# A change to a kernel

A Trainium2 kernel in raw Bass. Each change is traced through the code before it is run; then its result is given, and at the end why.

## The inputs

From the reference program:

~~~python
kernel_name = 'mk_flamingo_gated_d1_seqx_r2_73ea10'
~~~

The reference program's inputs, by name, type and shape:

~~~text
x: float32 [4, 1024, 512]
ctx_2048: float32 [4, 1024, 1024]
mask_BxS2_fk1: float32 [4, 1024]
g_xattn: float32 [1]
g_ffn: float32 [1]
L0_xattn_W_src: float32 [1024, 1024]
L0_xattn_b_src: float32 [1024]
L0_xattn_W_tgt: float32 [512, 512]
L0_xattn_b_tgt: float32 [512]
L0_xattn_W_out: float32 [512, 1024]
L0_xattn_b_out: float32 [512]
L0_ffn_w1: float32 [2048, 512]
L0_ffn_conv_w: float32 [2048, 1, 3]
L0_ffn_conv_b: float32 [2048]
L0_ffn_w2: float32 [512, 2048]
~~~

## The kernel

This version passes the check below. Parts that the changes do not touch are left out, as marked.

~~~python
from contextlib import ExitStack
import concourse.bass as bass
from concourse import mybir
F32 = mybir.dt.float32
F32R = mybir.dt.float32r
BF16 = mybir.dt.bfloat16
ALU = mybir.AluOpType
ACT = mybir.ActivationFunctionType
AX = mybir.AxisListType
P = 128
B, S, D, SRC = 4, 1024, 512, 1024
H, HD = 8, 64
HID = 2048
NT = S // P
KD, KS, KH = D // P, SRC // P, HID // P
CH = 512
NCH = B * S // CH
CT = CH // P
PAIRS = H // 2
MAGIC = 12582912.0
MASKED = -(2.0 ** 120)
# ... lines 22 to 27 stand in the diff
    qd = nc.dram_tensor("q_split", (B * PAIRS, 2, P, S), F32).ap()
# ... lines 29 to 31 left out
    x2_d = nc.dram_tensor("x2", (B * S, D), F32).ap()
    xi_d = nc.dram_tensor("x_int", (B * S, D), BF16).ap()
    w1q_d = nc.dram_tensor("w1_ternary", (D, HID), BF16).ap()
    w2q_d = nc.dram_tensor("w2_ternary", (HID, D), BF16).ap()
    with ExitStack() as ctx:
        used = {"at": 16512}
        def sb(name, shape, dt):
            size = 2 if dt == BF16 else 4
            for n in shape[1:]:
                size *= n
            t = nc.alloc_sbuf_tensor_at(name, shape, dt, offset=used["at"])
            used["at"] += (size + 31) // 32 * 32
            return t
        def sem(name):
            return ctx.enter_context(nc.semaphore(name))
        ps = ctx.enter_context(nc.psum_tensor("ps", [P, 8, 512], F32))
        ident = sb("ident", [P, P], F32)
        identb = sb("identb", [P, P], BF16)
        sumid = sb("sumid", [P, HD], F32)
        ones = sb("ones", [P, P], F32)
# ... lines 52 to 60 left out
        convw = sb("convw", [P, KH, 3], F32)
        convb = sb("convb", [P, KH], F32)
# ... lines 63 to 76 left out
        TOP_AB = used["at"]
# ... lines 78 to 96 left out
        CHL = used["at"]
# ... lines 98 to 107 left out
        w1q = sb("w1q", [P, KD, HID], BF16)
        w2q = sb("w2q", [P, KH, D], BF16)
        TOP_W = used["at"]
        SLOT = 4 * KS * CH
        VV = CHL + 4 * KD * CH
# ... lines 113 to 134 left out
        XN = used["at"]
# ... lines 136 to 158 left out
        used["at"] = XN + 4 * NT * D + 8 * S
        mt0 = sb("mt0", [16, 2, P], F32R)
        used["at"] = XN + 4 * NT * D + 8 * S + 4 * CH
        junk1 = sb("junk1", [P, 2, CH], BF16)
        D_SMALL = XN + 4 * NT * D + 8 * S
        used["at"] = TOP_W
        hT = sb("hT", [P, NT, HID], F32)
        xi = sb("xi", [P, NT, D], BF16)
# ... lines 167 to 186 stand in the diff
        assert used["at"] <= PERSIST
        used["at"] = D_SMALL
        hmax = sb("hmax", [P, KH, NT], F32)
# ... lines 190 to 198 stand in the diff
        act_wabs = sem("act_wabs")
# ... lines 200 to 203 left out
        sp_xa = [[sem(f"sp_xa{i}_{j}") for j in range(CT)] for i in range(2)]
# ... lines 205 to 254 left out
        dve_free5 = sem("dve_free5")
        dve_nm = sem("dve_nm")
        dve_inv = sem("dve_inv")
        dve_un = sem("dve_un")
# ... lines 259 to 264 left out
        pe_pv = sem("pe_pv")
# ... lines 266 to 273 stand in the diff
        dve_ln = sem("dve_ln")
        act_ln = sem("act_ln")
        dve_d = sem("dve_d")
        act_d = sem("act_d")
        pe_xt = sem("pe_xt")
        pe_row = sem("pe_row")
        pe_h = sem("pe_h")
        pool_tap = sem("pool_tap")
        pe_ct = sem("pe_ct")
        pe_ht = sem("pe_ht")
        pe_o = sem("pe_o")
# ... lines 285 to 294 left out
        A_DVE_N = n
        A_ACT = {name: i + 1 for i, name in enumerate([f"qh{m}" for m in range(PAIRS)])}
        A_ACT_N = len(A_ACT)
# ... lines 298 to 304 left out
        B_DVE_N = n
        B_ACT = {name: i + 1 for i, name in enumerate([f"kh{m}" for m in range(PAIRS)]
                                                      + [f"vh{j}" for j in range(CT)])}
        B_ACT_N = len(B_ACT)
        NG, UNITS, LEAD = B * PAIRS, 16 * B * PAIRS, 22
# ... lines 310 to 316 left out
        use4, use5, inv = {}, {}, {}
# ... lines 318 to 322 left out
        for s in range(MACROS):
# ... lines 324 to 334 left out
            for b, i in YS.get(s, ()):
                use5["y", b, i] = len(use5)
# ... lines 337 to 340 left out
        K_PART = 10
# ... lines 342 to 349 stand in the diff
            of_both = (0, dve_free4, use4["a", n]), (1, dve_free5, use5["b", n])
# ... lines 351 to 353 left out
        def counts(names):
            return {name: i + 1 for i, name in enumerate(names)}, len(names)
        LC_DVE, LC_DVE_N = counts([f"stat{i}" for i in range(NT)] + [f"aggr{i}" for i in range(NT)] + ["rstd", "neg", "nmr"]
                                  + [f"am{i}" for i in range(NT)] + ["amc", "rec", "asc", "adq"])
        LC_ACT, LC_ACT_N = counts(["std"] + [f"n{i}" for i in range(NT)]
                                  + [f"{w}{i - (w == 'c')}" for i in range(NT + 1) for w in ("r", "c")
                                     if not (w == "r" and i == NT) and not (w == "c" and i == 0)])
        LN_DVE, LN_DVE_N = counts([f"stat{i}" for i in range(NT)] + [f"aggr{i}" for i in range(NT)] + ["rstd"]
                                  + [f"ln{i}" for i in range(NT)] + [f"am{i}" for i in range(NT)]
# ... lines 363 to 379 stand in the diff
        w2q_flat = w2q_d.rearrange("(r a) c -> r (a c)", a=2)
        splits = []
        for src, hi, lo in ((wtT, wqh, wql), (woT[0:D, :], wo1h, wo1l)):
            v = src.rearrange("(k p) o -> p k o", p=P)
            for k in (0, 2):
                splits.append((v[:, k:k + 2, :], hi[:, k:k + 2, :], lo[:, k:k + 2, :]))
        for k in range(KS):
            splits.append((wsT[k * P:(k + 1) * P, :], wsh[:, k, :], wsl[:, k, :]))
# ... lines 388 to 391 left out
        N_FAST = 4
# ... lines 393 to 403 left out
        def _(sp):
# ... lines 405 to 449 left out
            nxt = [N_FAST]
# ... lines 451 to 568 left out
            def load_xi(b):
                sp.wait_ge(sp_xi_out, 16 * (b + 1))
                sp.dma_start(xi[:], xi_d[b * S:(b + 1) * S, :].rearrange("(j p) d -> p j d", p=P)).then_inc(sp_xi_in, 16)
# ... lines 572 to 604 left out
                    sp.dma_start(xi_d[(b - 1) * S:b * S, :].rearrange("(j p) d -> p j d", p=P), xic[:]).then_inc(sp_xi_out, 16)
# ... lines 606 to 627 stand in the diff
                _, hi, lo = splits[i]
# ... lines 629 to 641 left out
            for blk in range(2 * NG):
                for j in range(1, NT if blk < LAST else NT // 2):
# ... lines 644 to 648 left out
                    else:
# ... lines 650 to 671 stand in the diff
# ... lines 672 to 675 left out
                act.activation(pr[:, u % NP, :], ps[:, 2 * (u % 2):2 * (u % 2) + 2, :].rearrange("p a t -> p (a t)"), ACT.Exp,
                               bias=mcol[:, (u // 64) * NT + j:(u // 64) * NT + j + 1], scale=1.0 / HD ** 0.5).then_inc(act_p, 1)
            def upper(blk):
                b, m, t = blk // 8, blk % 8 // 2, blk % 2
                act.wait_ge(dve_un, blk + 1)
                if b:
                    act.wait_ge(pe_y, 8 * (b - 1) + 4 * t + 4)
                act.activation(uh[:, m, t * CH:(t + 1) * CH], un[:, blk % 2, :], ACT.Copy).then_inc(act_uh, 1)
# ... lines 684 to 686 left out
            def layer_norm(b, k):
                an, dn = b * LC_ACT_N, b * LC_DVE_N
# ... lines 689 to 691 left out
                if 12 <= k < 12 + NT:
                    i = k - 12
                    act.wait_ge(dve_lc, dn + LC_DVE["nmr"])
                    act.activation(lnx[:, i, :], bx[:, i, :], ACT.Identity, bias=nmr[:, i:i + 1],
                                   scale=rs2[:, 1, i:i + 1]).then_inc(act_lc, 1)
# ... lines 697 to 723 left out
        def _(act):
# ... lines 725 to 785 left out
            def b_chunk(b, half, last):
# ... lines 787 to 789 left out
                for m in range(PAIRS):
                    act.wait_ge(dve_b, c * B_DVE_N + B_DVE[f"k{m}"])
                    act.wait_ge(sp_k_out[m % 2], c * 64 + 32 * (m // 2) + 32)
                    act.activation(kqh[:, m % 2, :], kq[:, m % 2, :], ACT.Copy).then_inc(act_b, 1)
                for j in range(CT):
                    act.wait_ge(dve_b, c * B_DVE_N + B_DVE[f"v{j}"])
                    act.wait_ge(sp_v_out[j % 2], c * 32 + 16 * (j // 2) + 16)
                    act.activation(vst[:, j % 2, :], vf[:], ACT.Copy, scale=maskc[:, ds(c * CT + j, 1)]).then_inc(act_b, 1)
# ... lines 798 to 806 left out
            with act.Fori(0, B - 1) as b:
                for half in range(2):
                    b_chunk(b, half, False)
# ... lines 810 to 875 stand in the diff
            def done(name):
                dve.wait_ge(dve_ln, LN_DVE[name])
            def stats(i0):
                for i in range(i0, i0 + 4):
                    ln_stat(dve, b, i)
            def aggregate():
                for i in range(NT):
                    done(f"stat{i}")
                    dve.sem_inc(dve_tick, 1)
                    dve.bn_aggr(mv2[:, i, :], st2[:, i, :]).then_inc(dve_ln, 1)
            def normal():
                dve.wait_ge(act_std2, 1)
                dve.reciprocal(rs2[:, 1, :], rs2[:, 0, :]).then_inc(dve_ln, 1)
                done("rstd")
                for i in range(NT):
                    dve.tensor_scalar(xn[:, i, :], xn[:, i, :], mv2[:, i, 0:1], rs2[:, 1, i:i + 1], ALU.subtract, ALU.mult).then_inc(dve_ln, 1)
            def maxes(i0):
                for i in range(i0, i0 + 4):
                    done(f"ln{i}")
                    dve.tensor_reduce(amax[:, i:i + 1], xn[:, i, :], AX.X, ALU.max, apply_absolute_value=True).then_inc(dve_ln, 1)
            def scales():
                done(f"am{NT - 1}")
                dve.tensor_scalar(amax[:], amax[:], 1e-5, None, ALU.max).then_inc(dve_ln, 1)
                done("amc")
                dve.reciprocal(asc[:], amax[:]).then_inc(dve_ln, 1)
                done("rec")
                dve.tensor_scalar(asc[:], asc[:], 127.0, None, ALU.mult).then_inc(dve_ln, 1)
                dve.tensor_scalar(adq[:, b, :], amax[:], deq1, None, ALU.mult).then_inc(dve_ln, 1)
# ... lines 904 to 909 stand in the diff
                    dve.tensor_scalar(xi[:, i, :], xn[:, i, :], MAGIC, None, ALU.subtract).then_inc(dve_ln, 1)
            return [lambda: stats(0), lambda: stats(4), aggregate, normal, lambda: maxes(0),
                    lambda: (maxes(4), scales()), lambda: integers(0), lambda: integers(4)]
        def dve_tops(dve, n):
# ... lines 914 to 919 left out
            for e, free, use in heads(n):
                dve.wait_ge(pe_mx, n + 1)
                c = (8 * e + i) * 2 + kk
                dve.tensor_tensor_reduce(out=(junk1 if n < LEAD and n % 2 else junk)[:, e, :], in0=ps[:, first_bank(n) + e, :], in1=mbias[:, b % 2, kk * CH:(kk + 1) * CH], scale=-1.0,
                                         scalar=3.0e38, op0=ALU.add, op1=ALU.min, accum_out=nmv[:, c:c + 1]).then_inc(free, 1)
# ... lines 925 to 942 left out
        def c_dve(dve):
# ... lines 944 to 968 left out
            def layer_norm(b, k):
                dn = b * LC_DVE_N
                def done(name):
                    dve.wait_ge(dve_lc, dn + LC_DVE[name])
# ... lines 973 to 997 left out
            for s in range(MACROS - 1):
# ... lines 999 to 1013 left out
                if s == 123:
                    dve.wait_ge(pe_pv, 16 * (NG - 1))
                    dve_diagonal(dve, 0)
# ... lines 1017 to 1022 left out
# ... lines 1023 to 1033 stand in the diff
            dve.memset(eps, LN_EPS).then_inc(dve_const, 1)
# ... lines 1035 to 1056 left out
            def a_chunk(b, slot, first, last):
                c = b * 2 + slot
                dn, an = c * A_DVE_N, c * A_ACT_N
# ... lines 1060 to 1085 left out
                def turned_low(p):
                    j = fill_order(1 - slot)[p]
                    cols = turned(1 - slot, j)
# ... lines 1089 to 1128 left out
            def b_chunk(b, half, last):
                c = b * 2 + half
                dn, an = c * B_DVE_N, c * B_ACT_N
# ... lines 1132 to 1176 left out
            def last_chunk():
                dn, an = (NCH - 1) * B_DVE_N, (NCH - 1) * B_ACT_N
# ... lines 1179 to 1183 left out
                for m in range(PAIRS):
# ... lines 1185 to 1193 left out
                    dve.wait_ge(act_b, an + B_ACT[f"kh{m}"])
                    dve.wait_ge(dve_b, dn + B_DVE[f"k{m}"])
                    dve.tensor_tensor(kql[:, m % 2, :], kq[:, m % 2, :], kqh[:, m % 2, :].bitcast(F32), ALU.subtract).then_inc(dve_b, 1)
                for j in range(CT):
# ... lines 1198 to 1203 left out
                    if j:
                        dve.wait_ge(act_b, an + B_ACT[f"vh{j - 1}"])
                    dve.tensor_tensor(vf[:], ps[:, 4 + j, :], bv[:], ALU.add).then_inc(dve_b, 1)
                    dve_tops(dve, V_UNITS[j, KS])
                    if j % 2 == 0:
# ... lines 1209 to 1270 stand in the diff
                    between(k)
# ... lines 1272 to 1274 left out
                last = pe.matmul(acc, ll, rh, start=False, stop=k == n - 1)
# ... lines 1276 to 1283 stand in the diff
                pe.wait_ge(dve_ln, LN_DVE[f"xi{2 * u + 1}"])
            elif u == 0:
                pe.wait_ge(sp_xi_in, 16 * (b + 1))
            if u < 2:
                pe.wait_ge(act_ln, b * LN_ACT_N + LN_ACT["row"])
            else:
# ... lines 1290 to 1296 stand in the diff
            g, i, kk = n // 16, n % 16 // 2, n % 2
# ... lines 1298 to 1301 left out
            elif n - K_PART in (0, 1):
                pe.wait_ge(dve_b, (NCH - 1) * B_DVE_N + B_DVE[f"k{2 * (n - K_PART) + 1}"])
            if 2 <= n < LEAD:
                pe.wait_ge(dve_free4, use4["t", 0] + 1 if n == 16 else use4["a", n - 2] + 1)
                pe.wait_ge(dve_free5, use5["b", n - 2] + 1)
# ... lines 1307 to 1316 left out
        def c_pe(pe):
# ... lines 1318 to 1393 left out
            ln_turn(pe, 0, 2)
            ln_turn(pe, 0, 3)
            project(B - 1, 1)
            pe.wait_ge(sp_w1, 16)
            pe.wait_ge(act_ln, LN_ACT_N)
            pe_first(pe, 0, 0)
            project(B - 1, 2)
# ... lines 1401 to 1413 stand in the diff
        def _(pe):
            def turn(c):
                pe.wait_ge(dve_af, c * AF_DVE_N + AF_DVE_N)
                for k in range(KD):
                    for j in range(CT):
                        last = pe.transpose(ps[:, k, j * P:(j + 1) * P], lna[:, j, k * P:(k + 1) * P], ident[:])
# ... lines 1420 to 1485 left out
            def last_chunk():
# ... lines 1487 to 1496 left out
                for j in range(CT):
                    pe.wait_ge(dve_free4, use4["a", K_PART - 2 + j // 2] + 1)
                    pe.wait_ge(dve_free5, use5["b", K_PART - 2 + j // 2] + 1)
# ... lines 1500 to 1505 left out
                             lambda k: (wsh[:, k, D:2 * D], wsl[:, k, D:2 * D]), KS, between).then_inc(pe_bv, 1)
# ... lines 1507 to 1566 stand in the diff
    import numpy as np
# ... lines 1568 to 1571 left out
    def cols(v):
# ... lines 1573 to 1597 left out
    for name in _INS:
        v = np.ascontiguousarray(arrays[name])
        feed[f"in_{name}"] = v
        args.append(nc.dram_tensor(f"in_{name}", v.shape, mybir.dt.from_np(v.dtype), kind="ExternalInput").ap())
# ... lines 1602 to 1605 left out
~~~

## The check

Each version is built for the chip and then run in the instruction-level simulator with its race detector on. The run must end, and the outputs must be finite and agree with the reference within bounds. A version can fail by a data race, a semaphore race, a deadlock, NaN or inf, wrong values, a read of memory that it has not written, or a refusal by the build. The simulator fills memory that was never written with NaN and refuses most reads of bytes that still belong to an earlier tile. The race detector takes semaphore waits and drains, with what follows from them, as order. Queue order serves between TensorE's matmuls and transposes, except in the row-tile case below; on another engine it does not order a compute instruction's write after an earlier compute instruction's read, whatever the distance. It also counts as data races, when nothing orders them, two engines on one PSUM bank and 32-partition quadrant, reads included; two matmuls from different row tiles of one tiling mode into one bank and quadrant; and two Pool instructions in which different Q7 cores both read or both write the same 16 partitions, the cores being counted from each operand's start partition. A wait on an engine's compute instruction covers its earlier compute instructions. Most reads of SBUF or PSUM bytes last written under another tensor's name are refused, padding included.

## Change 1, to the kernel above

~~~diff
--- before.py
+++ after.py
@@ -22,6 +22,7 @@
 LN_EPS = 1e-5
 ds = bass.ds
 NP = 6
+RING = 4
 def flamingo_gated_block(nc, x, ctxT, mask, mask_cols, g_x, g_f, wsT, bk_cols, b_v, wtT, bq_cols, woT, b_out,
                          w1T, conv_w, conv_b, w2T, ident_d, sum_d, ones_d, out):
     kd = nc.dram_tensor("k_split", (B * PAIRS, 2, P, S), F32).ap()
@@ -167,20 +168,22 @@
         DIAG = used["at"]
         diag = sb("diag", [P, NT, P], F32)
         assert used["at"] <= TOP_AB + SLOT
-        used["at"] = DIAG - 2 * NT * D
+        used["at"] = TOP_AB + SLOT
         h_third = sb("h_third", [P, S], F32)
         last_tap = [sb("last_tap0", [P, S], F32), sb("last_tap1", [P, S], F32)]
-        used["at"] = TOP_AB + SLOT
-        assert used["at"] <= CHL
-        used["at"] = CHL
-        xiT = sb("xiT", [P, KD, S], BF16)
-        used["at"] = VV
+        row = [None, sb("row1", [P, S], F32)]
+        assert used["at"] == CHL
+        xiT = [sb("xiT0", [P, KD, S], BF16)]
+        assert used["at"] == VV
         h_first = sb("h_first", [P, 2, S], F32)
         h = [h_first[:, 0], h_first[:, 1], h_third[:]]
-        used["at"] = CHL + SLOT
-        x2 = sb("x2t", [P, NT, D], F32)
-        used["at"] = XN
+        assert used["at"] == CHL + SLOT
+        x2 = sb("x2t", [P, RING, D], F32)
         xn = sb("xn", [P, NT, D], F32)
+        xiT.append(sb("xiT1", [P, KD, S], BF16))
+        assert used["at"] == XN + 4 * NT * D
+        row[0] = sb("row0", [P, S], F32)
+        assert used["at"] <= XN + 4 * NT * D + 8 * S
         used["at"] = WO2
         hi8 = sb("hi8", [P, 2, HID], BF16)
         hq = sb("hq", [P, 2, KH, P], BF16)
@@ -190,9 +193,6 @@
         hm = sb("hm", [P, NT], F32)
         hsc = sb("hsc", [P, NT], F32)
         hdq = sb("hdq", [P, NT], F32)
-        used["at"] = XN + 4 * NT * D
-        row = sb("row", [P, S], F32)
-        assert used["at"] <= XN + 4 * NT * D + 8 * S + 3 * 2048
         sp_gates = sem("sp_gates")
         sp_const = sem("sp_const")
         sp_ident = sem("sp_ident")
@@ -266,8 +266,8 @@
         pe_z = sem("pe_z")
         pe_y = sem("pe_y")
         sp_xn_in = sem("sp_xn_in")
-        sp_x2_in = sem("sp_x2_in")
-        sp_out = sem("sp_out")
+        sp_x2_in = [sem(f"sp_x2_in{i}") for i in range(RING)]
+        sp_out = [sem(f"sp_out{i}") for i in range(RING)]
         sp_tick = sem("sp_tick")
         dve_tick = sem("dve_tick")
         pool_tick = sem("pool_tick")
@@ -342,8 +342,20 @@
         K_UNITS = {(m, part): 3 * m + part - 2 for m in range(PAIRS) for part in range(3) if m or part == 2}
         V_UNITS = {(0, 3): 10, (0, 6): 11, (0, 8): 12, (1, 3): 13, (1, 6): 14, (1, 8): 15,
                    (2, 5): 16, (2, 7): 17, (2, 8): 18, (3, 3): 19, (3, 6): 20, (3, 8): 21}
-        def pair(j):
-            return ps[:, 2 * (j % 3):2 * (j % 3) + 2, :].rearrange("p a t -> p (a t)")
+        PAIR = [[j % 3 for j in range(KH)]]
+        for b in range(1, B):
+            first_three = PAIR[b - 1][KH - 3:]
+            PAIR.append([first_three[j] if j < 3 else first_three[(j - 4) % 3] for j in range(KH)])
+        def pair(b, j):
+            return ps[:, 2 * PAIR[b][j]:2 * PAIR[b][j] + 2, :].rearrange("p a t -> p (a t)")
+        def out_bank(b, i):
+            return 2 * PAIR[b][KH - 3] + i % 2
+        def turned_bank(b, i):
+            return 2 * PAIR[b][KH - 2] if i % 2 else 6
+        def norm_bank(b):
+            return 2 if b == 0 else 6 if b == 1 else 2 * PAIR[b - 2][KH - 1]
+        def tile(b, j):
+            return (b * KH + j) % 3
         def y_bank(b, i):
             return 4 if b == B - 1 and i % 2 else 5
         def heads(n):
@@ -363,17 +375,44 @@
                                   + ["amc", "rec", "asc", "adq"]
                                   + [f"{w}{i}" for i in range(NT) for w in ("xr", "xi")])
         LN_ACT, LN_ACT_N = counts(["row"] + [f"xT{i}" for i in range(NT // 2)])
-        D_DVE, D_DVE_N = counts(["g0", "g1"]
-                                + [f"{w}{j + 2 * (w == 'g') - 2 * (w == 'hmax')}" for j in range(KH) for w in ("c0", "hmax", "g")
-                                   if not (w == "g" and j + 2 >= KH) and not (w == "hmax" and j < 2)]
-                                + [f"hmax{KH - 2}", f"hmax{KH - 1}", "hm", "hmc", "hrec", "hsc", "hdq"]
-                                + ["sc0a", "sc0", "sc1", "sc2"] + [f"{w}{i + 3 * (w == 'sc')}" for i in range(NT) for w in ("sc", "o")
-                                                           if not (w == "sc" and i + 3 >= NT)])
-        D_ACT, D_ACT_N = counts(["c1_0", "c2_0", "c1_1", "c2_1"]
-                                + [f"{w}{j + 2 * (w != 'silu')}" for j in range(KH) for w in ("c1_", "c2_", "silu")
-                                   if not (w != "silu" and j + 2 >= KH)]
-                                + ["sub0a", "sub0", "hTa0"] + [f"{w}{i + (w == 'sub')}" for i in range(NT) for w in ("sub", "hT")
-                                                               if not (w == "sub" and i == NT - 1)])
+        names = ["g0_0", "g0_1"]
+        for b in range(B):
+            for j in range(KH):
+                if b == 0 or j >= 3:
+                    names.append(f"c{b}_{j}")
+                if j >= 2:
+                    names.append(f"hmax{b}_{j - 2}")
+                if j + 2 >= KH and b + 1 < B:
+                    names.append(f"g{b + 1}_{j + 2 - KH}")
+                elif j + 2 < KH and (b == 0 or j + 2 >= 4):
+                    names.append(f"g{b}_{j + 2}")
+            names += [f"hmax{b}_{KH - 2}"] + ([f"c{b + 1}_0", f"g{b + 1}_2"] if b + 1 < B else []) + [f"hmax{b}_{KH - 1}"]
+            names += [f"{w}{b}" for w in ("hm", "hmc", "hrec", "hsc", "hdq")]
+            names += [f"sc{b}_0a", f"sc{b}_0", f"sc{b}_1"] + ([f"c{b + 1}_1"] if b + 1 < B else [])
+            names += [f"sc{b}_2"] + ([f"c{b + 1}_2"] if b + 1 < B else [])
+            for i in range(NT):
+                if i + 3 < NT:
+                    names.append(f"sc{b}_{i + 3}")
+                if i == NT - 1 and b + 1 < B:
+                    names.append(f"g{b + 1}_3")
+                names.append(f"o{b}_{i}")
+        D_DVE, _ = counts(names)
+        names = ["t0_0", "u0_0", "t0_1", "u0_1"]
+        for b in range(B):
+            for j in range(KH):
+                if j + 2 >= KH and b + 1 < B:
+                    names += [f"t{b + 1}_{j + 2 - KH}", f"u{b + 1}_{j + 2 - KH}"]
+                elif j + 2 < KH and (b == 0 or j + 2 >= 3):
+                    names += [f"t{b}_{j + 2}", f"u{b}_{j + 2}"]
+                names.append(f"silu{b}_{j}")
+            if b + 1 < B:
+                names += [f"t{b + 1}_2", f"u{b + 1}_2"]
+            names += [f"sub{b}_0a", f"sub{b}_0", f"hT{b}_0a"]
+            for i in range(NT):
+                if i + 1 < NT:
+                    names.append(f"sub{b}_{i + 1}")
+                names.append(f"hT{b}_{i}")
+        D_ACT, _ = counts(names)
         w1_flat = w1T.rearrange("d (a c) -> (d a) c", c=1024)
         w2_flat = w2T.rearrange("(r a) c -> r (a c)", a=2)
         w1q_flat = w1q_d.rearrange("d (a c) -> (d a) c", c=1024)
@@ -606,22 +645,25 @@
             sp.dma_start(w1q[:], w1q_d.rearrange("(k p) o -> p k o", p=P)).then_inc(sp_w1, 16)
             sp.wait_ge(sp_xi_out, 16 * (B - 1))
             sp.dma_start(w2q[:], w2q_d.rearrange("(k p) o -> p k o", p=P)).then_inc(sp_w2, 16)
+            sp.wait_ge(pe_xt, NT // 2)
+            load_xi(1)
             store_x2(B - 1)
             sp.wait_ge(sp_x2_out, 16 * B)
-            def load_x2(b):
-                sp.dma_start(x2[:], x2_d[b * S:(b + 1) * S, :].rearrange("(j p) d -> p j d", p=P)).then_inc(sp_x2_in, 16)
-            load_x2(0)
+            def load_x2(n):
+                sp.dma_start(x2[:, n % RING, :], x2_d[n * P:(n + 1) * P, :]).then_inc(sp_x2_in[n % RING], 16)
+            for n in range(RING):
+                load_x2(n)
             load_xn(B - 1)
-            for b in range(B):
-                if b + 1 < B - 1:
-                    sp.wait_ge(pe_ct, (b + 1) * KH)
-                    sp.wait_ge(pool_tap, (b + 1) * KH)
-                    load_xi(b + 1)
-                sp.wait_ge(dve_d, (b + 1) * D_DVE_N)
-                sp.dma_start(out[b * S:(b + 1) * S, :].rearrange("(j p) d -> p j d", p=P), x2[:]).then_inc(sp_out, 16)
-                sp.wait_ge(sp_out, 16 * (b + 1))
-                if b + 1 < B:
-                    load_x2(b + 1)
+            sp.wait_ge(pe_xt, 2 * (NT // 2))
+            load_xi(2)
+            for n in range(B * NT):
+                sp.wait_ge(dve_d, D_DVE[f"o{n // NT}_{n % NT}"])
+                sp.dma_start(out[n * P:(n + 1) * P, :], x2[:, n % RING, :]).then_inc(sp_out[n % RING], 16)
+                if 1 <= n <= B * NT - RING:
+                    sp.wait_ge(sp_out[(n - 1) % RING], 16 * ((n - 1) // RING + 1))
+                    load_x2(n - 1 + RING)
+            for i in range(RING):
+                sp.wait_ge(sp_out[i], 16 * (B * NT // RING))
         @block.gpsimd
         def _(pool):
             for i in range(N_FAST, N_SPLIT):
@@ -650,22 +692,22 @@
                         pool.wait_ge(pool_acc, 7 * blk + j - 1)
                         first = acc[:, blk % 2, :]
                     nc.gpsimd.tensor_tensor(acc[:, blk % 2, :], first, pr[:, (8 * blk + j) % NP, :], ALU.add).then_inc(pool_acc, 1)
-            with pool.Fori(0, B) as b:
+            for b in range(B):
                 for j in range(KH):
-                    pool.wait_ge(act_d, b * D_ACT_N + D_ACT[f"c2_{j}"])
+                    pool.wait_ge(act_d, D_ACT[f"u{b}_{j}"])
                     pool.sem_inc(pool_tick, 1)
-                    pool.wait_ge(dve_d, b * D_DVE_N + D_DVE[f"c0{j}"])
-                    nc.gpsimd.tensor_tensor(h[j % 3][:, 0:S - 1], h[j % 3][:, 0:S - 1], last_tap[j % 2][:, 0:S - 1], ALU.add).then_inc(pool_tap, 1)
+                    pool.wait_ge(dve_d, D_DVE[f"c{b}_{j}"])
+                    nc.gpsimd.tensor_tensor(h[tile(b, j)][:, 0:S - 1], h[tile(b, j)][:, 0:S - 1], last_tap[j % 2][:, 0:S - 1], ALU.add).then_inc(pool_tap, 1)
         def act_ln_std(act, b):
             act.wait_ge(dve_ln, LN_DVE[f"aggr{NT - 1}"])
             act.activation(rs2[:, 0, :], mv2[:, :, 1], ACT.Sqrt, bias=eps).then_inc(act_std2, 1)
         def act_ln_row(act, b):
             act.wait_ge(pe_row, b + 1)
-            act.activation(row[:], ps[:, 2:4, :].rearrange("p a t -> p (a t)"), ACT.Copy).then_inc(act_ln, 1)
+            act.activation(row[b % 2][:], ps[:, norm_bank(b):norm_bank(b) + 2, :].rearrange("p a t -> p (a t)"), ACT.Copy).then_inc(act_ln, 1)
         def act_ln_turned(act, b, u):
             act.wait_ge(pe_xt, b * (NT // 2) + u + 1)
-            act.activation(xiT[:, :, u * 2 * P:(u + 1) * 2 * P].rearrange("p k (j t) -> p j k t", j=2),
-                           ps[:, 2 + u % 2, :].bitcast(BF16).rearrange("p (j k t) -> p j k t", k=KD, j=2), ACT.Copy).then_inc(act_ln, 1)
+            act.activation(xiT[b % 2][:, :, u * 2 * P:(u + 1) * 2 * P].rearrange("p k (j t) -> p j k t", j=2),
+                           ps[:, norm_bank(b) + u % 2, :].bitcast(BF16).rearrange("p (j k t) -> p j k t", k=KD, j=2), ACT.Copy).then_inc(act_ln, 1)
         def c_act(act):
             def exp(u):
                 blk, j = u // NT, u % NT
@@ -810,66 +852,74 @@
             for half in range(2):
                 b_chunk(B - 1, half, half == 1)
             c_act(act)
-            def ffn(b, nxt):
-                dn, an = b * D_DVE_N, b * D_ACT_N
-                def taps(j):
-                    act.wait_ge(dve_d, dn + D_DVE[f"g{j}"])
-                    if j >= 3:
-                        act.wait_ge(pe_ct, b * KH + j - 2)
-                    act.activation(h[j % 3], pair(j), ACT.Identity, bias=convb[:, j:j + 1],
-                                   scale=convw[:, j, 1:2]).then_inc(act_d, 1)
-                    if j >= 2:
-                        act.wait_ge(pool_tap, b * KH + j - 1)
-                    act.activation(last_tap[j % 2][:, 0:S - 1], pair(j)[:, 1:S], ACT.Copy, scale=convw[:, j, 2:3]).then_inc(act_d, 1)
-                def integers(i):
-                    if i == 0:
-                        for part, cols in (("a", slice(0, HID // 2)), ("", slice(HID // 2, HID))):
-                            act.wait_ge(dve_d, dn + D_DVE["sc0" + part])
-                            act.activation(hi8[:, 0, cols], hT[:, 0, cols], ACT.Copy, bias=-MAGIC).then_inc(act_d, 1)
-                        return
-                    act.wait_ge(dve_d, dn + D_DVE[f"sc{i}"])
-                    if i >= 2:
-                        act.wait_ge(pe_ht, b * (NT + 1) + i)
-                    act.activation(hi8[:, i % 2, :], hT[:, i, :], ACT.Copy, bias=-MAGIC).then_inc(act_d, 1)
-                taps(0)
-                taps(1)
+            def taps(b, j):
+                n = b * KH + j
+                act.wait_ge(dve_d, D_DVE[f"g{b}_{j}"])
+                if n >= 3:
+                    act.wait_ge(pe_ct, n - 2)
+                act.activation(h[tile(b, j)], pair(b, j), ACT.Identity, bias=convb[:, j:j + 1],
+                               scale=convw[:, j, 1:2]).then_inc(act_d, 1)
+                if n >= 2:
+                    act.wait_ge(pool_tap, n - 1)
+                act.activation(last_tap[j % 2][:, 0:S - 1], pair(b, j)[:, 1:S], ACT.Copy, scale=convw[:, j, 2:3]).then_inc(act_d, 1)
+            def integers(b, i):
+                if i == 0:
+                    for part, cols in (("a", slice(0, HID // 2)), ("", slice(HID // 2, HID))):
+                        act.wait_ge(dve_d, D_DVE[f"sc{b}_0" + part])
+                        act.activation(hi8[:, 0, cols], hT[:, 0, cols], ACT.Copy, bias=-MAGIC).then_inc(act_d, 1)
+                    return
+                act.wait_ge(dve_d, D_DVE[f"sc{b}_{i}"])
+                if i >= 2:
+                    act.wait_ge(pe_ht, b * (NT + 1) + i)
+                act.activation(hi8[:, i % 2, :], hT[:, i, :], ACT.Copy, bias=-MAGIC).then_inc(act_d, 1)
+            def turned_units(b, i):
+                act.wait_ge(pe_ht, b * (NT + 1) + i + 2)
+                if i >= 2:
+                    act.wait_ge(pe_o, b * NT + i - 1)
+                bank = turned_bank(b, i)
+                act.activation(hq[:, i % 2].rearrange("p j t -> p (j t)"),
+                               ps[:, bank:bank + 2, :].rearrange("p a t -> p (a t)").bitcast(BF16), ACT.Copy).then_inc(act_d, 1)
+            taps(0, 0)
+            taps(0, 1)
+            act_ln_row(act, 1)
+            for u in range(NT // 2):
+                act_ln_turned(act, 1, u)
+            for b in range(B):
                 for j in range(KH):
-                    if j + 2 < KH:
-                        taps(j + 2)
+                    if j + 2 >= KH and b + 1 < B:
+                        taps(b + 1, j + 2 - KH)
+                    elif j + 2 < KH and (b == 0 or j + 2 >= 3):
+                        taps(b, j + 2)
                     act.wait_ge(pe_ct, b * KH + j + 1)
                     act.activation(hT[:, :, j * P:(j + 1) * P], ps[:, 6:8, :].rearrange("p a (i t) -> p (a i) t", t=P),
                                    ACT.Silu).then_inc(act_d, 1)
-                integers(0)
-                for i in range(NT):
-                    if i == 0:
-                        for t in range(2):
-                            if t:
-                                integers(1)
-                            act.wait_ge(pe_ht, b * (NT + 1) + t + 1)
-                            act.activation(hq[:, 0, 8 * t:8 * t + 8].rearrange("p j t -> p (j t)"), ps[:, 4 + t, :].bitcast(BF16),
-                                           ACT.Copy).then_inc(act_d, 1)
-                        continue
+                if b + 1 < B:
+                    taps(b + 1, 2)
+                integers(b, 0)
+                for t in range(2):
+                    if t:
+                        integers(b, 1)
+                    act.wait_ge(pe_ht, b * (NT + 1) + t + 1)
+                    act.activation(hq[:, 0, 8 * t:8 * t + 8].rearrange("p j t -> p (j t)"), ps[:, turned_bank(b, 0) + t, :].bitcast(BF16),
+                                   ACT.Copy).then_inc(act_d, 1)
+                for i in range(1, NT):
                     if i + 1 < NT:
-                        integers(i + 1)
-                    act.wait_ge(pe_ht, b * (NT + 1) + i + 2)
-                    if i >= 2:
-                        act.wait_ge(pe_o, b * NT + i - 1)
-                    act.activation(hq[:, i % 2].rearrange("p j t -> p (j t)"),
-                                   ps[:, 4 + 2 * (i % 2):6 + 2 * (i % 2), :].rearrange("p a t -> p (a t)").bitcast(BF16), ACT.Copy).then_inc(act_d, 1)
-                    if b == B - 2 and i == 1:
-                        act_ln_std(act, b + 1)
-                    if nxt and i == NT - 2:
-                        act_ln_row(act, b + 1)
-                if nxt:
-                    for u in range(NT // 2):
-                        act_ln_turned(act, b + 1, u)
-            for b in range(B):
-                ffn(b, b + 1 < B)
+                        integers(b, i + 1)
+                    turned_units(b, i)
+                    if b == 0 and i == 1:
+                        act_ln_std(act, B - 1)
+                    if b + 2 < B and i == 4:
+                        act_ln_row(act, b + 2)
+                    if b + 2 < B and i in (5, 6):
+                        act_ln_turned(act, b + 2, 2 * (i - 5))
+                        act_ln_turned(act, b + 2, 2 * (i - 5) + 1)
         def ln_stat(dve, b, i):
             if i == 0:
                 dve.wait_ge(sp_xn_in, 16)
             dve.bn_stats(st2[:, i, :], xn[:, i, :]).then_inc(dve_ln, 1)
         def dve_diagonal(dve, b):
+            if b:
+                dve.wait_ge(pe_row, b)
             dve.tensor_tensor(diag[:], ident[:].unsqueeze(1).broadcast_to([P, NT, P]),
                               adq[:, b, :].unsqueeze(2).broadcast_to([P, NT, P]), ALU.mult).then_inc(dve_diag, 1)
         def ln_steps(dve, b):
@@ -904,6 +954,7 @@
                 done("adq")
                 dve_diagonal(dve, b)
             def integers(i0):
+                dve.wait_ge(pe_xt, b * (NT // 2))
                 for i in range(i0, i0 + 4):
                     dve.tensor_scalar(xn[:, i, :], xn[:, i, :], asc[:, i:i + 1], MAGIC, ALU.mult, ALU.add).then_inc(dve_ln, 1)
                     done(f"xr{i}")
@@ -1023,11 +1074,14 @@
             dve.wait_ge(act_ln, LN_ACT["row"])
             for j in range(2):
                 dve_scaled(dve, 0, j)
+            dve_diagonal(dve, 1)
             for i in range(NT // 2, NT):
                 finish(B - 1, i)
         def dve_scaled(dve, b, j):
+            if j == 0:
+                dve.wait_ge(act_ln, b * LN_ACT_N + LN_ACT["row"])
             dve.wait_ge(pe_h, b * KH + j + 1)
-            dve.tensor_tensor(pair(j), pair(j), row[:], ALU.mult).then_inc(dve_d, 1)
+            dve.tensor_tensor(pair(b, j), pair(b, j), row[b % 2][:], ALU.mult).then_inc(dve_d, 1)
         @block.vector
         def _(dve):
             dve.memset(magic, MAGIC)
@@ -1209,62 +1263,77 @@
                         ternary(NCH - 1, j // 2)
             last_chunk()
             c_dve(dve)
-            def ffn(b, nxt):
-                dn, an = b * D_DVE_N, b * D_ACT_N
-                def done(name):
-                    dve.wait_ge(dve_d, dn + D_DVE[name])
-                def biggest(j):
-                    dve.wait_ge(act_d, an + D_ACT[f"silu{j}"])
-                    dve.tensor_reduce(hmax[:, j, :], hT[:, :, j * P:(j + 1) * P], AX.X, ALU.max, apply_absolute_value=True).then_inc(dve_d, 1)
-                def round_up(i):
-                    if i == 0:
-                        for cols in (slice(0, HID // 2), slice(HID // 2, HID)):
-                            dve.tensor_scalar(hT[:, 0, cols], hT[:, 0, cols], hsc[:, 0:1], MAGIC, ALU.mult, ALU.add).then_inc(dve_d, 1)
-                        return
-                    dve.tensor_scalar(hT[:, i, :], hT[:, i, :], hsc[:, i:i + 1], MAGIC, ALU.mult, ALU.add).then_inc(dve_d, 1)
-                if b:
-                    dve.wait_ge(act_ln, b * LN_ACT_N + LN_ACT["row"])
-                    for j in range(2):
-                        dve_scaled(dve, b, j)
-                for j in range(KH):
-                    done(f"g{j}")
-                    dve.wait_ge(act_d, an + D_ACT[f"c2_{j}"])
-                    dve.scalar_tensor_tensor(out=h[j % 3][:, 1:S], in0=pair(j)[:, 0:S - 1], scalar=convw[:, j, 0:1], in1=h[j % 3][:, 1:S],
-                                             op0=ALU.mult, op1=ALU.add).then_inc(dve_d, 1)
-                    if j >= 2:
-                        biggest(j - 2)
-                    if j + 2 < KH:
-                        dve_scaled(dve, b, j + 2)
-                biggest(KH - 2)
-                biggest(KH - 1)
-                done(f"hmax{KH - 1}")
+            def done(name):
+                dve.wait_ge(dve_d, D_DVE[name])
+            def first_tap(b, j):
+                done(f"g{b}_{j}")
+                dve.wait_ge(act_d, D_ACT[f"u{b}_{j}"])
+                units = h[tile(b, j)]
+                dve.scalar_tensor_tensor(out=units[:, 1:S], in0=pair(b, j)[:, 0:S - 1], scalar=convw[:, j, 0:1], in1=units[:, 1:S],
+                                         op0=ALU.mult, op1=ALU.add).then_inc(dve_d, 1)
+            def biggest(b, j):
+                dve.wait_ge(act_d, D_ACT[f"silu{b}_{j}"])
+                dve.tensor_reduce(hmax[:, j, :], hT[:, :, j * P:(j + 1) * P], AX.X, ALU.max, apply_absolute_value=True).then_inc(dve_d, 1)
+            def unit_scales(b):
+                done(f"hmax{b}_{KH - 1}")
                 dve.tensor_reduce(hm[:], hmax[:].rearrange("p j i -> p i j"), AX.X, ALU.max).then_inc(dve_d, 1)
-                done("hm")
+                done(f"hm{b}")
                 dve.tensor_scalar(hm[:], hm[:], 1e-5, None, ALU.max).then_inc(dve_d, 1)
-                done("hmc")
+                done(f"hmc{b}")
                 dve.reciprocal(hsc[:], hm[:]).then_inc(dve_d, 1)
-                done("hrec")
+                done(f"hrec{b}")
                 dve.tensor_scalar(hsc[:], hsc[:], 127.0, None, ALU.mult).then_inc(dve_d, 1)
                 dve.tensor_scalar(hdq[:], hm[:], deq2, None, ALU.mult).then_inc(dve_d, 1)
-                done("hdq")
-                for i in range(3):
-                    round_up(i)
-                dve.wait_ge(sp_x2_in, b * 16 + 16)
-                steps = ln_steps(dve, b + 1) if b == B - 2 else [lambda: None] * NT
-                if b < B - 2:
-                    dve_diagonal(dve, b + 1)
-                for i in range(2):
-                    steps[i]()
+                done(f"hdq{b}")
+            def round_up(b, i):
+                if i == 0:
+                    for cols in (slice(0, HID // 2), slice(HID // 2, HID)):
+                        dve.tensor_scalar(hT[:, 0, cols], hT[:, 0, cols], hsc[:, 0:1], MAGIC, ALU.mult, ALU.add).then_inc(dve_d, 1)
+                    return
+                dve.tensor_scalar(hT[:, i, :], hT[:, i, :], hsc[:, i:i + 1], MAGIC, ALU.mult, ALU.add).then_inc(dve_d, 1)
+            def add_out(b, i):
+                dve.wait_ge(sp_x2_in[i % RING], 16 * (b * NT // RING + i // RING + 1))
+                dve.wait_ge(pe_o, b * NT + i + 1)
+                dve.scalar_tensor_tensor(out=x2[:, i % RING, :], in0=ps[:, out_bank(b, i), :], scalar=hdq[:, i:i + 1], in1=x2[:, i % RING, :],
+                                         op0=ALU.mult, op1=ALU.add).then_inc(dve_d, 1)
+            norm_steps = ln_steps(dve, B - 1)
+            for b in range(B):
+                for j in range(KH):
+                    if b == 0 or j >= 3:
+                        first_tap(b, j)
+                    if j >= 2:
+                        biggest(b, j - 2)
+                    if j + 2 >= KH and b + 1 < B:
+                        dve_scaled(dve, b + 1, j + 2 - KH)
+                    elif j + 2 < KH and (b == 0 or j + 2 >= 4):
+                        dve_scaled(dve, b, j + 2)
+                biggest(b, KH - 2)
+                if b + 1 < B:
+                    first_tap(b + 1, 0)
+                    dve_scaled(dve, b + 1, 2)
+                biggest(b, KH - 1)
+                unit_scales(b)
+                round_up(b, 0)
+                round_up(b, 1)
+                if b + 1 < B:
+                    first_tap(b + 1, 1)
+                round_up(b, 2)
+                if b + 1 < B:
+                    first_tap(b + 1, 2)
+                if b == 0:
+                    dve_diagonal(dve, 2)
+                    norm_steps[0]()
+                    norm_steps[1]()
                 for i in range(NT):
                     if i + 3 < NT:
-                        round_up(i + 3)
-                    if i + 2 < NT:
-                        steps[i + 2]()
-                    dve.wait_ge(pe_o, b * NT + i + 1)
-                    dve.scalar_tensor_tensor(out=x2[:, i, :], in0=ps[:, i % 2, :], scalar=hdq[:, i:i + 1], in1=x2[:, i, :],
-                                             op0=ALU.mult, op1=ALU.add).then_inc(dve_d, 1)
-            for b in range(B):
-                ffn(b, b + 1 < B)
+                        round_up(b, i + 3)
+                    if b == 0 and i in (0, 2, 3):
+                        norm_steps[2 + i - i // 2]()
+                    if b == 1 and i < 3:
+                        norm_steps[5 + i]()
+                    if i == NT - 1 and b + 1 < B:
+                        dve_scaled(dve, b + 1, 3)
+                    add_out(b, i)
         def split_mm(pe, acc, lhs, rhs, n, between=None):
             for k in range(n):
                 if between:
@@ -1276,8 +1345,12 @@
             return last
         def ln_row(pe, b):
             pe.wait_ge(dve_diag, b + 1)
+            if b == 1:
+                pe.wait_ge(dve_un, 2 * NG)
+            elif b >= 2:
+                pe.wait_ge(dve_d, D_DVE[f"c{b - 1}_2"])
             for t in range(2):
-                last = pe.matmul(ps[:, 2 + t, :], ones[:], diag[:, 4 * t:4 * t + 4, :], start=True, stop=True)
+                last = pe.matmul(ps[:, norm_bank(b) + t, :], ones[:], diag[:, 4 * t:4 * t + 4, :], start=True, stop=True)
             last.then_inc(pe_row, 1)
         def ln_turn(pe, b, u):
             if b == B - 1:
@@ -1290,7 +1363,7 @@
                 pe.wait_ge(act_ln, b * LN_ACT_N + LN_ACT[f"xT{u - 2}"])
             for j in range(2):
                 for k in range(KD):
-                    last = pe.transpose(ps[:, 2 + u % 2, :].bitcast(BF16)[:, (j * KD + k) * P:(j * KD + k + 1) * P],
+                    last = pe.transpose(ps[:, norm_bank(b) + u % 2, :].bitcast(BF16)[:, (j * KD + k) * P:(j * KD + k + 1) * P],
                                         xi[:, 2 * u + j, k * P:(k + 1) * P], identb[:])
             last.then_inc(pe_xt, 1)
         def pe_tops(pe, n):
@@ -1401,13 +1474,31 @@
             pe_first(pe, 0, 1)
             for i in range(3, NT):
                 project(B - 1, i)
+                if i == 5:
+                    ln_row(pe, 1)
+                if i in (6, 7):
+                    ln_turn(pe, 1, 2 * (i - 6))
+                    ln_turn(pe, 1, 2 * (i - 6) + 1)
         def pe_first(pe, b, j):
-            if j >= 3:
-                pe.wait_ge(dve_d, b * D_DVE_N + D_DVE[f"c0{j - 3}"])
-                pe.wait_ge(act_d, b * D_ACT_N + D_ACT[f"c2_{j - 3}"])
+            if b and j == 0:
+                pe.wait_ge(act_ln, b * LN_ACT_N + LN_ACT_N)
+            if b == 0 and j >= 3 or j >= 6:
+                pe.wait_ge(dve_d, D_DVE[f"c{b}_{j - 3}"])
+                pe.wait_ge(act_d, D_ACT[f"u{b}_{j - 3}"])
+            elif b and j < 3:
+                pe.wait_ge(dve_d, D_DVE[f"c{b - 1}_{KH - 3 + j}"])
+                pe.wait_ge(act_d, D_ACT[f"u{b - 1}_{KH - 3 + j}"])
+            elif b and j == 3:
+                pe.wait_ge(dve_d, D_DVE[f"c{b}_2"])
+                if b + 1 < B:
+                    pe.wait_ge(act_ln, (b + 1) * LN_ACT_N + LN_ACT_N)
+            elif b and j == 4:
+                pe.wait_ge(dve_d, D_DVE[f"o{b - 1}_{NT - 1}"])
+            elif b:
+                pe.wait_ge(act_d, D_ACT[f"hT{b - 1}_{NT - 1}"])
             for t in range(2):
                 for k in range(KD):
-                    last = pe.matmul(ps[:, 2 * (j % 3) + t, :], w1q[:, k, j * P:(j + 1) * P], xiT[:, k, t * 512:(t + 1) * 512],
+                    last = pe.matmul(ps[:, 2 * PAIR[b][j] + t, :], w1q[:, k, j * P:(j + 1) * P], xiT[b % 2][:, k, t * 512:(t + 1) * 512],
                                      start=k == 0, stop=k == KD - 1)
             last.then_inc(pe_h, 1)
         @block.tensor
@@ -1507,60 +1598,70 @@
                     pe_tops(pe, V_UNITS[j, KS])
             last_chunk()
             c_pe(pe)
-            def ffn(b, nxt):
-                dn, an = b * D_DVE_N, b * D_ACT_N
-                def turn_h(i):
-                    if i == 0:
-                        pe.wait_ge(act_d, an + D_ACT["sub0a"])
-                    else:
-                        pe.wait_ge(act_d, an + D_ACT[f"sub{i}"])
-                    if i >= 2:
-                        pe.wait_ge(act_d, an + D_ACT[f"hT{i - 2}"])
-                    for j in range(KH):
-                        if i == 0 and j == KH // 2:
-                            last.then_inc(pe_ht, 1)
-                            pe.wait_ge(act_d, an + D_ACT["sub0"])
-                        last = pe.transpose(ps[:, 4 + 2 * (i % 2) + j // 8, :].bitcast(BF16)[:, (j % 8) * P:(j % 8 + 1) * P],
-                                            hi8[:, i % 2, j * P:(j + 1) * P], identb[:])
-                    last.then_inc(pe_ht, 1)
-                pe.wait_ge(act_ln, b * LN_ACT_N + LN_ACT_N)
-                for j in range(3):
-                    if b == 0 and j == 2:
-                        pe.wait_ge(dve_free5, use5["y", B - 1, NT - 1] + 1)
-                    if b or j == 2:
-                        pe_first(pe, b, j)
+            def turn_h(b, i):
+                if i == 0:
+                    pe.wait_ge(act_d, D_ACT[f"sub{b}_0a"])
+                else:
+                    pe.wait_ge(act_d, D_ACT[f"sub{b}_{i}"])
+                if i >= 2:
+                    pe.wait_ge(act_d, D_ACT[f"hT{b}_{i - 2}"])
+                if i == 1 and b + 1 < B:
+                    pe.wait_ge(dve_d, D_DVE[f"c{b + 1}_1"])
                 for j in range(KH):
-                    if j + 3 < KH:
+                    if i == 0 and j == KH // 2:
+                        last.then_inc(pe_ht, 1)
+                        pe.wait_ge(act_d, D_ACT[f"sub{b}_0"])
+                    last = pe.transpose(ps[:, turned_bank(b, i) + j // 8, :].bitcast(BF16)[:, (j % 8) * P:(j % 8 + 1) * P],
+                                        hi8[:, i % 2, j * P:(j + 1) * P], identb[:])
+                last.then_inc(pe_ht, 1)
+            def turn_units(b, j):
+                pe.wait_ge(pool_tap, b * KH + j + 1)
+                if j:
+                    pe.wait_ge(act_d, D_ACT[f"silu{b}_{j - 1}"])
+                elif b:
+                    pe.wait_ge(act_d, D_ACT[f"hT{b - 1}_{NT - 2}"])
+                else:
+                    pe.wait_ge(act_ln, 2 * LN_ACT_N)
+                for i in range(NT):
+                    last = pe.transpose(ps[:, 6 + i // 4, (i % 4) * P:(i % 4 + 1) * P], h[tile(b, j)][:, i * P:(i + 1) * P], ident[:])
+                last.then_inc(pe_ct, 1)
+            def second(b, i):
+                pe.wait_ge(act_d, D_ACT[f"hT{b}_{i}" if i else f"hT{b}_0a"])
+                if i >= 2:
+                    pe.wait_ge(dve_d, D_DVE[f"o{b}_{i - 2}"])
+                elif b + 1 < B:
+                    pe.wait_ge(dve_d, D_DVE[f"c{b + 1}_0"])
+                for j in range(KH):
+                    if i == 0 and j == KH // 2:
+                        turn_h(b, 1)
+                        pe.wait_ge(act_d, D_ACT[f"hT{b}_0"])
+                    last = pe.matmul(ps[:, out_bank(b, i), :], hq[:, i % 2, j, :], w2q[:, j, :], start=j == 0, stop=j == KH - 1)
+                last.then_inc(pe_o, 1)
+            pe.wait_ge(dve_free5, use5["y", B - 1, NT - 1] + 1)
+            pe_first(pe, 0, 2)
+            for b in range(B):
+                for j in range(KH):
+                    if j + 3 >= KH and b + 1 < B:
+                        pe_first(pe, b + 1, j + 3 - KH)
+                    elif j + 3 < KH and (b == 0 or j + 3 >= 4):
                         pe_first(pe, b, j + 3)
-                    pe.wait_ge(pool_tap, b * KH + j + 1)
-                    if j >= 1:
-                        pe.wait_ge(act_d, an + D_ACT[f"silu{j - 1}"])
-                    for i in range(NT):
-                        last = pe.transpose(ps[:, 6 + i // 4, (i % 4) * P:(i % 4 + 1) * P], h[j % 3][:, i * P:(i + 1) * P], ident[:])
-                    last.then_inc(pe_ct, 1)
-                turn_h(0)
+                    if b == 0 or j:
+                        turn_units(b, j)
+                turn_h(b, 0)
                 if b == 0:
                     pe.wait_ge(sp_w2, 16)
                 for i in range(NT):
-                    if i + 1 < NT and i:
-                        turn_h(i + 1)
-                    pe.wait_ge(act_d, an + D_ACT[f"hT{i}" if i else "hTa0"])
-                    if i >= 2:
-                        pe.wait_ge(dve_d, dn + D_DVE[f"o{i - 2}"])
-                    for j in range(KH):
-                        if i == 0 and j == KH // 2:
-                            turn_h(1)
-                            pe.wait_ge(act_d, an + D_ACT["hT0"])
-                        last = pe.matmul(ps[:, i % 2, :], hq[:, i % 2, j, :], w2q[:, j, :], start=j == 0, stop=j == KH - 1)
-                    last.then_inc(pe_o, 1)
-                    if nxt and i == NT - 3:
-                        ln_row(pe, b + 1)
-                    if nxt and i >= NT - 2:
-                        for u in range(2):
-                            ln_turn(pe, b + 1, 2 * (i - (NT - 2)) + u)
-                pe.wait_ge(dve_d, dn + D_DVE[f"o{NT - 1}"])
-            for b in range(B):
-                ffn(b, b + 1 < B)
+                    if i and i + 1 < NT:
+                        turn_h(b, i + 1)
+                    second(b, i)
+                    if b + 2 < B and i == 3:
+                        ln_row(pe, b + 2)
+                    if b + 2 < B and i in (4, 5):
+                        ln_turn(pe, b + 2, 2 * (i - 4))
+                        ln_turn(pe, b + 2, 2 * (i - 4) + 1)
+                    if b + 1 < B and i == NT - 2:
+                        pe_first(pe, b + 1, 3)
+                        turn_units(b + 1, 0)
 _INS = ["x", "ctxT", "mask", "mask_cols", "g_x", "g_f", "wsT", "bk_cols", "b_v", "wtT", "bq_cols", "woT", "b_out",
         "w1T", "conv_w", "conv_b", "w2T", "ident", "sumid", "ones"]
 def kernel(**inputs):
~~~

### Trace

1. Hunks in diff order.
- `RING = 4` is new.
- Layout: `h_third`, `last_tap0/1` and a new `row1` go to TOP_AB+SLOT. `xiT` becomes two tiles, `x2` becomes a 4-slot ring, `xn` moves, `xiT1` follows it, and `row0` takes the old `row` address.
- `sp_x2_in` and `sp_out` become four semaphores each.
- `PAIR`, `out_bank`, `turned_bank`, `norm_bank` and `tile` are new, and the D_DVE/D_ACT name lists are absolute.
- SP: `load_xi(1)` and `load_xi(2)` come earlier, and x2 goes tile by tile.
- Pool: the loop is unrolled.
- ACT, DVE and PE: the head of batch b+1 is interleaved with the second matmul of batch b, and norms 1, 2 and 3 move earlier.

2. Space. `SLOT` is 4·8·512 = 16384. Four tiles of 4096 B end at TOP_AB+32768, where `== CHL` is asserted. `xiT0` takes 8192 and ends at VV. `h_first` takes 8192 and ends at CHL+SLOT. Ring 8192 + `xn` 16384 + `xiT1` 8192 = 32768, so the next assertion needs XN = CHL+32768. That is exactly where the old 16 KiB `x2t` ended. The addresses of CHL and XN are in left-out lines. `row0` ends at XN+16384+4096, inside its bound.

3. Banks. PAIR[0] ends 1, 2, 0 for j = 13, 14, 15. For b ≥ 1, j = 0..5 gives 1, 2, 0, 0, 1, 2, and the tail is again 1, 2, 0. Hence output banks are 2 and 3, odd turned units use 4–5, even ones 6–7. Norm banks are 2, 6, 0, 0.

4. Does the head of b+1 collide with the output banks? `pe_first(b+1,0)` writes banks 2–3 after `c{b}_13` and `u{b}_13`. `second` for i < 2 waits for `c{b+1}_0`, and `first_tap` itself waited for `u{b+1}_0`, so both readers are finished. `turn_h(b,1)` waits for `c{b+1}_1` before banks 4–5. For b = 3 these waits vanish, but `turn_units(3,14)` and `(3,15)` waited on `pool_tap`, which follows c and u. Ordered.

5. Banks 0–1: `ln_row(b+2)` waits for `c{b+1}_2`. `pe_first(b+1,3)` waits for that and for all of norm b+2. `pe_first(b+1,4)` reuses 2–3 after `o{b}_7`, and `pe_first(b+1,5)` reuses 4–5 after `hT{b}_7`. From j = 6 the pair of j-3 is the same pair, and its c and u are awaited.

6. Banks 6–7: `turn_units(b+1,0)` waits for `hT{b}_6`, the last even read. Norm 1 uses them after `dve_un >= 2*NG`, and `turn_units(0,0)` waits for `act_ln >= 2*LN_ACT_N`. The left-out attention lines decide whether `dve_un` is the last reader. From unit `LEAD` on, the `use4`/`use5` traffic belongs to banks 4 and 5.

7. Counter order. DVE at b = 0, j = 14 runs `c0_14`, `hmax0_12`, `g1_0`, and j = 15 runs `c0_15`, `hmax0_13`, `g1_1`. Then come `hmax0_14`, `c1_0`, `g1_2`, `hmax0_15`, matching the list. At b = 1, j = 0 and 1 emit nothing, and j = 2 emits `hmax1_0`, `g1_4` in both. The tail has `g{b+1}_3` before `o{b}_7` in both. ACT: `taps(b+1,2)` precedes `sub{b}_0a`, then `hT0a`, `sub1`, `hT0` match too.

8. Deadlock at the batch edge? ACT at j = 14 needs `g1_0`. That needs `pe_h` 17, issued by PE at j = 13 after `c0_13`/`u0_13`; DVE needs `u0_14` and `silu0_12` before it. ACT at j = 15 needs `g1_1`, which follows `silu0_13`. `taps(1,2)` needs `g1_2`, after `silu0_14`. No cycle.

9. Deadlock in the tail? DVE waits for `pe_h` 20 before `o0_7`. PE issues `pe_first(1,3)` at i = 6, needing `c1_2` and norm 2. ACT finishes norm 2 at i = 6 after `hT0_6`. Its `xT2`/`xT3` transposes are issued by PE at i = 5, needing `xT0`/`xT1` from ACT's i = 5. PE's `second(0,6)` needs only `o0_4`. It closes.

10. Norm 3: `aggregate` at i = 0, ACT `act_ln_std` at i = 1, `normal` at i = 2. `scales` in b = 1 calls `dve_diagonal(3)`, which waits for `pe_row` 3, produced in b = 0. `integers` waits for `pe_xt >= 12`, so norm 2 has read `xi`. `load_xi(2)` waits for `pe_xt` 8, and that batch was already stored to DRAM under `sp_xi_out`.

11. Same-engine reuse, which queue order does not cover outside TensorE. `silu(b+1,0)` overwrites `hT` after ACT's own read in `sub{b}_7`. It waits for `pe_ct`, whose `turn_units` waited for `hT{b}_6`, later than `sub{b}_7` in ACT's list. That closes it. The same chain covers `hsc`, since sub7 waited for sc7, and `hi8`. `hdq` is read by `o{b}_7`; `pe_first(b+1,4)` waits for it and `scaled` waits for `pe_h`.

12. `h` tiles: n = b·16+j, and `pe_ct >= n-2` covers tile n-3. `last_tap` parity survives since 16 is even, and `pool_tap >= n-1` covers n-2. `row0` is rewritten for norm 2 after sc0 values that follow `g0_15`. `xiT0` is rewritten after `pe_xt`, which covers PE's earlier `pe_first(0,15)`. Row 1 and `xiT1` repeat this for norm 3.

13. Ring: slot i%4 waits for 16·(2b+i//4+1), so n = 31 waits for 128, the eighth load. SP reloads slot (n-1)%4 after its own `sp_out` count; n = 28 loads tile 31. Each slot has its own semaphore with one transfer in flight, as the Trainium skill's DMA page asks. The DVE add before the store is awaited through `dve_d`.

14. First use at the join with attention. `norm 1` in PE follows `project(B-1,5)`. Its `dve_diag` 2 is issued by DVE after `g0_1`, before `finish(B-1,4)`, and `pe_first(0,1)` is already queued, so there is no cycle. `dve_diagonal(1)` waits for `pe_row` 1. ACT then writes `row1`, `last_tap0/1` and `xiT1` (XN+8192 upward) possibly while `store_x2(B-1)` still runs. Whether the stored tile lies there stands in left-out lines. The `x2` and `xn` loads keep `sp_x2_out >= 16 * B`. All of `row1`, `xiT1` (4·256 columns) and `h_third` are written in full before reading, and `last_tap` is read only in its written S-1 columns.

15. Weighing: every printed edge closes. The riskiest new access is the early ACT write of `xiT1` and the `last_tap` tiles over attention-phase memory, whose tenants are not printed. Among the visible ones it is `silu(b+1,0)` over `hT`, closed by `pe.wait_ge(act_d, D_ACT[f"hT{b - 1}_{NT - 2}"])`. The forecast is a pass, with a data race at the join as the remaining risk.

Verdict before the run: it passes the check (chance of passing: 73 in 100).

### Result

The version passed the check. It also gave the right result on a Trainium2 chip.

## Why change 1 passed

A near version deadlocked:

~~~text
DeadlockException: Deadlock detected!
simulate(): machine quiescent with 8 timeline(s) still parked — deadlock:
  Core 0: DVE waits for PE, PE waits for ACT, ACT waits for DVE.
  The program has branches, so an instruction said to be still to come may never run.
  Core 0: DVE is stuck at I-7750 (TensorScalarPtr, kernel.py:1297): pe_o (Sem214) is 1 and must be >= 2. PE I-15739 (Matmult, kernel.py:1635) would add 1, but comes 33 instructions after I-15705, where PE is stuck; 30 more instructions would add to it.
[cut]
~~~

From that version to this one:

~~~diff
--- before.py
+++ after.py
@@ -903,10 +903,10 @@
                     act.activation(hq[:, 0, 8 * t:8 * t + 8].rearrange("p j t -> p (j t)"), ps[:, turned_bank(b, 0) + t, :].bitcast(BF16),
                                    ACT.Copy).then_inc(act_d, 1)
-                if b == 0:
-                    act_ln_std(act, B - 1)
                 for i in range(1, NT):
                     if i + 1 < NT:
                         integers(b, i + 1)
                     turned_units(b, i)
+                    if b == 0 and i == 1:
+                        act_ln_std(act, B - 1)
                     if b + 2 < B and i == 4:
                         act_ln_row(act, b + 2)
@@ -1323,10 +1323,13 @@
                 if b == 0:
                     dve_diagonal(dve, 2)
-                steps = norm_steps[0:5] if b == 0 else norm_steps[5:8] if b == 1 else []
+                    norm_steps[0]()
+                    norm_steps[1]()
                 for i in range(NT):
                     if i + 3 < NT:
                         round_up(b, i + 3)
-                    if i < len(steps):
-                        steps[i]()
+                    if b == 0 and i in (0, 2, 3):
+                        norm_steps[2 + i - i // 2]()
+                    if b == 1 and i < 3:
+                        norm_steps[5 + i]()
                     if i == NT - 1 and b + 1 < B:
                         dve_scaled(dve, b + 1, 3)
~~~

The easiest place to break was the handshake for norm 3 inside batch 0. `act_ln_std` waits for `aggr7`, and ACT runs its list in order. In this version `if b == 0 and i in (0, 2, 3): norm_steps[2 + i - i // 2]()` picks step 2, `aggregate`, at i = 0. It is therefore issued ahead of `add_out(0, 0)`. ACT reaches `act_ln_std` only after `turned_units(0, 1)`, which gives `hT0_1`. `normal` follows at i = 2; `add_out(0, 1)` before it needs only work that ACT issues ahead of `act_ln_std`.

The near version ran the five steps at i = 0 to 4, so `aggregate` came at i = 2, behind `add_out(0, 1)`. That add needs `pe_o` 2. ACT stood in `act_ln_std` before its loop, so neither `sub0_2` nor `hT0_1` was issued. PE needs both before `second(0, 1)` finishes. The message agrees: DVE waits for PE, PE for ACT, ACT for DVE, with `pe_o` at 1 and needed at 2. PE's stop at I-15705 is likely the `sub0_2` wait of `turn_h(0, 2)`; the message does not name it.

The rule is in the code: a producer must not stand behind a wait that its consumer's later work meets. By the printed order, either move alone would break this cycle (not run).

The trace in hindsight. The pass was forecast, but the deciding place was only recited. Step 10 has the order right ("`aggregate` at i = 0, ACT `act_ln_std` at i = 1, `normal` at i = 2") and never asks whether `pe_o` 2 can arrive. Steps 8 and 9 test other cycles.

Step 9 is false in "needs only `o0_4`": `second(0, 6)` also waits for `hT0_6`. ACT issues that before its norm work of i = 6, so no cycle follows.

Steps 6 and 14 rested on left-out lines: the last reader of banks 6 and 7, and the attention-phase tenants under `xiT1` and `row1`. The check's pass settles both for the simulator's race detector. Step 15 ranked the join first and did not list the norm 3 handshake.

To carry over. When steps of one phase are interleaved into another on several in-order engines, place each cross-engine wait and its producer in both issue lists. Check that nothing ahead of the producer needs work the waiting engine issues after its wait.
